# A change to a kernel

A Trainium2 kernel in raw Bass. Each change is traced through the code before it is run; then its result is given, and at the end why.

## The inputs

From the reference program:

~~~python
kernel_name = 'mk_adaln_ffn_d1_seqx_r4_66b874'
~~~

The reference program's inputs, by name, type and shape:

~~~text
x: float32 [4, 512, 512]
cond_2048: float32 [4, 512]
L0_cond_W_emb: float32 [512, 1024]
L0_cond_b_emb: float32 [1024]
L0_cond_g_norm: float32 [512]
L0_cond_W_qkv: float32 [512, 1536]
L0_cond_g_q: float32 [32]
L0_cond_g_k: float32 [32]
L0_cond_W_out: float32 [512, 512]
L0_ffn_ln1_w: float32 [512]
L0_ffn_ln2_w: float32 [512]
L0_ffn_kv_d_w: float32 [512, 128]
L0_ffn_q_d_w: float32 [512, 128]
L0_ffn_k_u_w: float32 [128, 256]
L0_ffn_v_u_w: float32 [128, 512]
L0_ffn_q_u_w: float32 [128, 256]
L0_ffn_rope_k_w: float32 [512, 256]
L0_ffn_rope_q_w: float32 [128, 256]
L0_ffn_o_w: float32 [512, 512]
L0_ffn_sh_gate: float32 [512, 256]
L0_ffn_sh_up: float32 [512, 256]
L0_ffn_sh_down: float32 [256, 512]
L0_ffn_r_gate: float32 [7, 512, 256]
L0_ffn_r_up: float32 [7, 512, 256]
L0_ffn_r_down: float32 [7, 256, 512]
L0_ffn_router_w: float32 [512, 7]
L0_ffn_router_b: float32 [7]
~~~

## The kernel

This version passes the check below. Parts that the changes do not touch are left out, as marked.

~~~python
from contextlib import ExitStack
import math
import numpy as np
import concourse.bass as bass
from concourse import mybir
F32 = mybir.dt.float32
F32R = mybir.dt.float32r
I32 = mybir.dt.int32
ALU = mybir.AluOpType
ACT = mybir.ActivationFunctionType
AX = mybir.AxisListType
P = 128
B, S, D = 4, 512, 512
NT, NC = S // P, D // P
H, DH = 16, 32
RD = DH // 2
LAT = 128
INNER = 256
NE, NR = 8, 7
NI = INNER // P
HPG, NG = P // DH, H * DH // P
SCALE = float(DH) ** -0.5
SCALING = 8.0
EPS_COND, EPS_FFN = 1e-6, 1e-5
NEG = -1e30
MAGIC = 0x5F3759DF
XSTACK = 3 * DH
NSTK = 8
VW = DH + 1
NPR = H // 2
HALF = P // 2
OW = HALF + VW
STEPS_P = 2 * NT
NB = 2 * B
STEPS_H = H * NT
NSTEPS = NB * STEPS_H
LEAD = 14
LAG = 2
GROUP = 4
NX = 2 * GROUP
def phase(k):
    return 1 if k < B else 2
def normalize(j):
    return ([("square", j, t) for t in range(NT)], [("norm", j, n) for n in range(4)], [("scale", j, t) for t in range(NT)])
def before_heads(j):
    keys = [key for part in normalize(j) for key in part] + [("x", j, c) for c in range(NC)]
    for n in range(2 * NT):
        keys += [("qk", j, n)] + ([("hsum", j, n - 1)] if n else [])
    keys += [("hsum", j, 2 * NT - 1)] + [("v", j, t) for t in range(NT)] + [("hnorm", j, n) for n in range(4)]
    for g in range(2):
        keys += [("hscale", j, g, c) for c in "kq"] + [("turn", j, g, c) for c in "kq"]
    return keys
def beside_heads(k):
    i, j, after, at = k - 1, k + 1, k + 2, {}
    def put(steps, keys):
        for m, key in zip(steps, keys):
            at.setdefault(m, []).append(key)
    each = lambda kind, b, n: [(kind, b, x) for x in range(n)]
    turns = lambda b, g: [("turn", b, g, c) for c in "kq"]
    hscales = lambda b, g: [("hscale", b, g, c) for c in "kq"]
    last = j == NB
    if i >= 0:
        put((4,), [("back", i, NPR - 1)])
        put((6,), [("turn_o", i, NC - 1)])
        put((9, 11, 13, 15) if last else (23, 27, 31, 35) if phase(i) == 1 and k < B else (25, 29, 33, 37), each("out", i, NT))
        if phase(i) == 2:
            put((10, 12, 14, 16) if last else (26, 30, 34, 38), each("square2", i, NT))
            put((17, 18, 19, 20) if last else (39, 40, 41, 42), each("norm2", i, 4))
            put((21, 21, 22, 22) if last else (44, 45, 46, 47), each("scale2", i, NT))
            put((23, 25, 27, 29) if last else (49, 51, 53, 55), each("x2", i, NC))
            put((31, 33) if last else (57, 59), each("router", i, 2))
    if k == 0:
        square, norm, scale = normalize(j)
        put((4, 5, 6, 7), square)
        put((8, 8, 9, 9), norm)
        put((10, 10, 11, 11), scale)
        for g, m in ((2, 1), (3, 9)):
            put((m, m + 1), hscales(0, g))
            put((m + 3, m + 5), turns(0, g))
    if j < NB:
        put((12, 13, 15, 16) if k == 0 else (0, 1, 2, 3), each("x", j, NC))
    if j < NB and phase(j) == 1:
        for n, m in enumerate((17, 18, 20, 21, 23, 24, 26, 27) if k == 0 else (3, 5, 7, 11, 13, 15, 19, 21)):
            put((m, m + 2), [("qk", j, n), ("hsum", j, n)])
        put((30, 31, 32, 33) if k == 0 else (24, 25, 26, 27), each("hnorm", j, 4))
        put((26, 30, 33, 39) if k == B - 2 else (39, 47, 55, 61), each("v", j, NT))
        for g in range(NG):
            late = 3 if k == 0 and g == 0 else 0
            put((28, 29) if g == 0 and k else (33, 34) if g == 0 else (30 + 8 * g, 31 + 8 * g), hscales(j, g))
            put((32 + 8 * g + late, 34 + 8 * g + late), turns(j, g))
    elif j < NB:
        put((5, 7), [("kv_d", j), ("q_d", j)])
        for n in range(2 * NT):
            put((9 + 2 * n, 10 + 2 * n), [("qk", j, n), ("rope", j, n)])
        put((27, 31, 35, 39), each("v", j, NT))
        for g in range(NG):
            put((32 + 8 * g, 34 + 8 * g), turns(j, g))
    if after < NB:
        square, norm, scale = normalize(after)
        put((40, 41, 42, 43), square)
        put((44, 45, 46, 47), norm)
        put((51, 52, 53, 54), scale)
    for p in range(NPR - 1):
        put((STEPS_P * p + 12,), [("back", k, p)])
    put((22, 38, 54) if last else (38, 46, 54), each("turn_o", k, NC - 1))
    if k == 0:
        put(range(40, 40 + NC), [("wo1", n) for n in range(NC)])
    if k == B - 2:
        put(range(57, 64), [("w2", n) for n in range(7)])
    if k == B:
        put(range(51, 55), [("wo2", n) for n in range(4)])
    if last:
        put(range(40, 40 + NC + NI), [("ws", n) for n in range(NC + NI)])
    return at
FIRST = before_heads(0)
BESIDE = [beside_heads(k) for k in range(NB)]
LAST = NB - 1
AFTER = [("back", LAST, NPR - 1), ("turn_o", LAST, NC - 1)] + [("out", LAST, t) for t in range(NT)]
AFTER += [("square2", LAST, t) for t in range(NT)] + [("x2", LAST, c) for c in range(NC)] + [("router", LAST, n) for n in range(2)]
def head_step(M):
    k, m = divmod(M, STEPS_H)
    p, n = divmod(m, STEPS_P)
    return k, 2 * p + n % 2, n // 2
def max_turn(M):
    p, m = divmod(M + LEAD - STEPS_P - 1, STEPS_P)
    return p if m == 0 and 0 < p < NB * NPR else None
def loads_at(m):
    if m % STEPS_P:
        return ()
    q = m // STEPS_P + 3
    return (q // NPR, q % NPR),
def pair_done(M):
    m = M - (STEPS_P - 1) - LAG - 1
    return m // STEPS_P if m >= 0 and m % STEPS_P == 0 else None
IN_ORDER = list(FIRST) + [("max", 0)]
for M_ in range(NSTEPS):
    IN_ORDER += [("max", max_turn(M_))] if max_turn(M_) else []
    IN_ORDER += BESIDE[M_ // STEPS_H].get(M_ % STEPS_H, [])
IN_ORDER += AFTER
def numbered(kinds):
    return {key: n for n, key in enumerate(x for x in IN_ORDER if kinds(x))}
RING_NO = numbered(lambda x: x[0] in ("max", "x", "qk", "v", "turn", "kv_d", "q_d", "back", "turn_o", "out", "x2", "router"))
VALUE_NO = numbered(lambda x: x[0] in ("x", "turn") and x[1] < B and x[-1] != "k")
HI_NO = numbered(lambda x: x[0] in ("kv_d", "q_d", "turn_o", "x2") or x[0] in ("x", "turn") and x not in VALUE_NO)
NV = len(VALUE_NO)
NSHARED = B * NT
NROUTED = (2 * B * S - NR) // P + NR
NTILES = NSHARED + NROUTED
EARLY = 12
ROUTED = range(EARLY, EARLY + NROUTED)
SPARE = P
def shared_no(i):
    return i if i < EARLY else i - NROUTED
LAST_EXPERT = NR - 1
EXPERT_ORDER = (0, 1, 3, 2, 4, 5, 6)
SMALL_AT, TILES_AT, TILES_SIZE = 1152, 8160, 24576
WEIGHTS_AT, SBUF_END = TILES_AT + TILES_SIZE, 229344
class Ring:
    def __init__(self, name, sem, banks, no=None):
        self.banks, self.n, self.no = banks, len(banks), no
        self.full = [sem(f"{name}_full{i}") for i in range(self.n)]
        self.free = [sem(f"{name}_free{i}") for i in range(self.n)]
    def item(self, m):
        return self.no[m] if self.no else m
    def bank(self, m):
        return self.banks[self.item(m) % self.n]
    def wait_free(self, eng, m):
        m = self.item(m)
        if m >= self.n:
            eng.wait_ge(self.free[m % self.n], m // self.n)
    def wait_full(self, eng, m):
        m = self.item(m)
        eng.wait_ge(self.full[m % self.n], m // self.n + 1)
    def wait_read(self, eng, m):
        m = self.item(m)
        eng.wait_ge(self.free[m % self.n], m // self.n + 1)
    def filled(self, ins, m):
        ins.then_inc(self.full[self.item(m) % self.n], 1)
    def cleared(self, ins, m):
        ins.then_inc(self.free[self.item(m) % self.n], 1)
def build(nc, x_d, cond_d, wemb_d, bemb_d, gnorm_d, wqkv_d, gq_d, gk_d, wout_d, ln1_d, ln2_d, kvd_d,
          qd_d, ku_d, vu_d, qu_d, rk_d, rq_d, ow_d, gate_d, up_d, down_d, rw_d, rb_d, cos_d, sin_d,
          out_d):
    dram = lambda name, shape: nc.dram_tensor(name, shape, F32, kind="Internal").ap()
# ... lines 185 to 189 left out
    with ExitStack() as ctx:
        sem = lambda name: ctx.enter_context(nc.semaphore(name))
        psum = ctx.enter_context(nc.psum_tensor("psum", [P, 8, 512], F32))
        at = lambda name, where, shape, dt=F32: nc.alloc_sbuf_tensor_at(name, shape, dt, offset=where)
        class Strip:
            def __init__(self, where):
                self.where = where
            def __call__(self, name, shape, dt=F32):
                t = at(name, self.where, shape, dt)
                self.where += -(-math.prod(shape[1:]) * 4 // 32) * 32
                return t
# ... lines 201 to 226 left out
        xth, xtl = tiles("tile_x_hi", [P, 2, NC, P], F32R), tiles("tile_x_lo", [P, 2, NC, P], F32R)
        hth, htl = tiles("tile_h_hi", [P, 2, NI, P], F32R), tiles("tile_h_lo", [P, 2, NI, P], F32R)
        sg, hv = tiles("tile_gate", [P, 2, INNER]), tiles("tile_h", [P, 2, INNER])
        yb = tiles("tile_y", [P, 2, D])
# ... lines 231 to 262 left out
        last_ = Strip(WEIGHTS_AT)
        esh, esl = last_("shared_hi", [P, NC + NI, 512], F32R), last_("shared_lo", [P, NC + NI, 512], F32R)
        es_raw = at("shared_raw", WEIGHTS_AT + 4 * (NC + NI) * 512, [P, NC + NI, 512])
        erh, erl = last_("routed_hi", [P, NR, NC + NI, 512], F32R), last_("routed_lo", [P, NR, NC + NI, 512], F32R)
        ew_size = 4 * (NC + NI) * 512
        er_lo_at = last_.where - NR * ew_size
        ew_raw = [at(f"expert{e}_raw", er_lo_at + e * ew_size, [P, NC + NI, 512]) for e in range(NR)]
        assert rest.where <= last_.where <= SBUF_END
        apart = Strip(er_lo_at - ew_size)
# ... lines 272 to 332 left out
        XB, GB, HB, YB = (4, 5), (2, 3), 6, 7
        X2_SLOT, ROUTER_SLOT, UPTO_SLOT, COUNT_SLOT, TABLE_SLOT = 1, (2, 3), 4, 5, (6, 7)
        STEP_COUNTED, STEP_TABLE = 28, (50, 61)
        SPLIT = [(s, e, h) for e, at_ in zip(EXPERT_ORDER, ((0, 1), (1, 2), (3, 4), (5, 5), (6, 7), (8, 9), (10, 10)))
                 for h, s in enumerate(at_)]
        CONSTANTS, MEMORY = 8, 4
        def before(key, kind):
            return sum(x[0] == kind for x in IN_ORDER[:IN_ORDER.index(key)])
        W2_D, W2_KU, W2_Q, W2_VU = 0, 2048, 2304, 2816
        W2_CUT = [(n * 512, 512) for n in range(6)] + [(3072, 256)]
        def wait_stack(eng, p):
            eng.wait_ge(stack_ld[p % 4], 96 * (p // 4 + 1))
        block = ctx.enter_context(nc.Block())
        @block.sync
        def _(sp):
            def split_no(j, g):
                return NG * j + g + 1
            def store_k(j, g):
                ring.wait_read(sp, ("turn", j, g, "k"))
                if j:
                    for a in range(2):
                        wait_stack(sp, NPR * (j - 1) + 2 * g + a)
                sp.dma_start(split_s[g][:, 2:4], split[:, 2:4, :].bitcast(F32)).then_inc(k_st, 16)
            def store_q(j, g):
                if j < B:
                    sp.wait_ge(v_lo, VALUE_NO["turn", j, g, "q"] + 1)
                else:
                    ring.wait_read(sp, ("turn", j, g, "q"))
                sp.dma_start(split_s[g][:, 0:2], split[:, 0:2, :].bitcast(F32)).then_inc(q_st, 16)
            def load_pair(k, q):
                p = NPR * k + q
                if p >= 4:
                    sk.wait_full(sp, STEPS_P * (p - 4) + STEPS_P - 1)
                src = split_s[q // 2].rearrange("(h p) c t -> p c h t", p=DH)
                heads, at_ = slice(q % 2 * 2, q % 2 * 2 + 2), p % 4 * 2
                for n, (stored, parts) in enumerate(((k_st, (2, 2, 3)), (q_st, (0, 1, 0)))):
                    sp.wait_ge(stored, 16 * split_no(k, q // 2))
                    for role, c in enumerate(parts):
                        sp.dma_start(stack[DH * role:DH * role + DH, 1 - n, at_:at_ + 2, :].bitcast(F32),
                                     src[:, c, heads, :]).then_inc(stack_ld[p % 4], 16)
            def place_rows(p):
                ring.wait_read(sp, ("max", p))
                at_ = p % 4 * 2
                sp.dma_start(stack[XSTACK:XSTACK + 1, 0, at_:at_ + 2, :].bitcast(F32).rearrange("a h (t c) -> a (h t) c", c=P),
                             mrow[DH * (p % 2):DH * (p % 2) + 2 * NT, :].bitcast(F32)).then_inc(rows_ld[p % 2], 16)
            def load_x(j):
                if j:
                    ring.wait_full(sp, ("x", j - 1, NC - 1))
                if j < B:
                    src = x_d[j].rearrange("(t p) n -> p t n", p=P)
                else:
                    src = x1_s[j - B]
                    sp.wait_ge(y1_st, 16 * (j - B + 1))
                sp.dma_start(xt[:, :, :], src).then_inc(x_ld, 16)
            def store_x1(i):
                for t in (NT - 2, NT - 1):
                    ring.wait_read(sp, ("out", i, t))
                sp.dma_start(x1_s[i], yt[:, :, :]).then_inc(y1_st, 16)
            def load_residuals(i):
                if i > B:
                    ring.wait_full(sp, ("x2", i - 1, NC - 1))
                    sp.wait_ge(x2_st, 16 * (i - B))
                    sp.wait_ge(acc_st, 16 * (i - B))
                else:
                    sp.wait_ge(y1_st, 16 * B)
                sp.dma_start(yt[:, :, :], x_d[i - B].rearrange("(t p) n -> p t n", p=P)).then_inc(r_ld, 16)
                sp.dma_start(res[:, :, :], x1_s[i - B]).then_inc(r_ld, 16)
            def store_acc(i):
                sp.wait_ge(acc_ok, NT * (i - B + 1))
                sp.dma_start(by_batch(acc_s)[i - B], yt[:, :, :]).then_inc(acc_st, 16)
            def store_x2(i):
                sp.wait_ge(h_n, NT * (i - B + 1))
                sp.dma_start(by_batch(x2_s)[i - B], res[:, :, :]).then_inc(x2_st, 16)
            sp.dma_start(vrow[0:16, :], cond_d.rearrange("b (c p) -> (b c) p", p=P)).then_inc(v_ld, 16)
            for row, rows, src in ((16, 8, bemb_d), (24, 4, gnorm_d), (28, 4, ln1_d)):
                sp.dma_start(vrow[row:row + rows, :], src.rearrange("(c p) -> c p", p=P)).then_inc(v_ld, 16)
            for row, src in ((32, gq_d), (33, gk_d)):
                sp.dma_start(vrow[row:row + 1, :].rearrange("a (h d) -> a h d", d=DH),
                             src.rearrange("(a d) -> a d", a=1).unsqueeze(1).broadcast_to([1, HPG, DH])).then_inc(v_ld, 16)
            load_x(0)
            for n in range(2):
                sp.dma_start(wemb[:, 2 * n:2 * n + 2, :],
                             wemb_d.rearrange("(k p) n -> p k n", p=P)[:, 2 * n:2 * n + 2]).then_inc(wemb_ld, 16)
            for c in range(NC):
                sp.dma_start(w1_raw[:, c, :], wqkv_d[c * P:(c + 1) * P, :]).then_inc(w1_ld[c // 2], 16)
            sp.dma_start(rope[:, 0], cos_d.rearrange("(t p) r -> p t r", p=P)).then_inc(v2_ld, 16)
            sp.dma_start(rope[:, 1], sin_d.rearrange("(t p) r -> p t r", p=P)).then_inc(v2_ld, 16)
            sp.dma_start(rwt[:, :, 0:NR], rw_d.rearrange("(c p) e -> p c e", p=P)).then_inc(v2_ld, 16)
            sp.dma_start(rb[:, 0:NR], rb_d.rearrange("(a e) -> a e", a=1).broadcast_to([P, NR])).then_inc(v2_ld, 16)
            sp.dma_start(o1_raw[:, :, :], wout_d.rearrange("(c p) n -> p c n", p=P)).then_inc(o1_ld, 16)
            sp.wait_ge(c_ok, CONSTANTS)
            for t_ in (acc_s, x2_s):
                sp.dma_start(t_[B * S:, :], oh[:, 0, :].bitcast(F32)).then_inc(spare_set, 16)
            for g in range(2):
                store_k(0, g)
                store_q(0, g)
                for a in range(2):
                    load_pair(0, 2 * g + a)
            load_x(1)
            place_rows(0)
            for k in range(NB):
                i, j = k - 1, k + 1
                for m in range(STEPS_H):
                    if max_turn(k * STEPS_H + m) is not None:
                        place_rows(max_turn(k * STEPS_H + m))
                    if i >= B and m == (0 if k == LAST else 12):
                        load_residuals(i)
                    for next_, q in loads_at(m):
                        if k + next_ < NB and (k or m):
                            load_pair(k + next_, q)
                    if m == (20 if k == 0 else 4) and k + 2 < NB:
                        load_x(k + 2)
                    if i >= 0 and phase(i) == 1 and m == 44:
                        store_x1(i)
                    if i >= 0 and phase(i) == 2 and m == (20 if k == LAST else 44):
                        store_acc(i)
                    if i >= 0 and phase(i) == 2 and m == (28 if k == LAST else 52):
                        store_x2(i)
                    for key in BESIDE[k].get(m, ()):
                        if key[0] == "turn":
                            {"k": store_k, "q": store_q}[key[3]](*key[1:3])
                    if k == B - 2 and m == 44:
                        ring.wait_full(sp, ("v", B - 1, NT - 1))
                        fc = lambda w: w.rearrange("(c p) n -> p c n", p=P)
                        for to, width, src in ((0, 128, kvd_d), (128, 128, qd_d), (256, 256, rk_d)):
                            sp.dma_start(w2_raw[:, 0:2048].rearrange("p (c n) -> p c n", c=NC)[:, :, to:to + width],
                                         fc(src)).then_inc(w2_ld, 16)
                        for to, width, src in ((W2_KU, 256, ku_d), (W2_Q, 256, qu_d), (W2_Q + 256, 256, rq_d),
                                               (W2_VU, 512, vu_d)):
                            sp.dma_start(w2_raw[:, to:to + width], src).then_inc(w2_ld, 16)
                    if k == B and m == 44:
                        ring.wait_full(sp, ("out", B - 1, NT - 1))
                        sp.dma_start(o2_raw[:, :, :], ow_d.rearrange("(c p) n -> p c n", p=P)).then_inc(o2_ld, 16)
                        sp.dma_start(ln2row[:, :], ln2_d.rearrange("(a n) -> a n", a=1).broadcast_to([P, D])).then_inc(o2_ld, 16)
                    if k == NB - 1 and m == 36:
                        ring.wait_full(sp, ("v", LAST, NT - 1))
                        for to, src in ((0, gate_d), (INNER, up_d)):
                            sp.dma_start(es_raw[:, 0:NC, to:to + INNER],
                                         src[0].rearrange("(c p) i -> p c i", p=P)).then_inc(es_ld, 16)
                        sp.dma_start(es_raw[:, NC:, :], down_d[0].rearrange("(c p) i -> p c i", p=P)).then_inc(es_ld, 16)
            load_residuals(LAST)
            def load_rows(i):
                u = shared_no(i)
                if i >= 2:
                    sp.wait_ge(t_mm, i - 1)
                sp.dma_start(xg[:, i % 2, :], x2_s[u * P:(u + 1) * P, :]).then_inc(xg_ld[i % 2], 16)
            def load_acc(i):
                u = shared_no(i)
                if i in (ROUTED.stop, ROUTED.stop + 1):
                    for q in range(2):
                        sp.wait_ge(y_added[q], 16 * (NROUTED // 2))
                elif i >= 2:
                    sp.wait_ge(y_st[i % 2], 16 * (u // 2))
                sp.dma_start(yb[:, i % 2, :], acc_s[u * P:(u + 1) * P, :]).then_inc(acc_ld[i % 2], 16)
            def store(i):
                u = shared_no(i)
                sp.wait_ge(y_out, i + 1)
                sp.dma_start((acc_s if i < EARLY else out_rows)[u * P:(u + 1) * P, :], yb[:, i % 2, :])\
                    .then_inc(y_st[i % 2], 16)
            for i in range(2):
                sp.wait_ge(x2_st, 16 * (B - 1))
                load_rows(i)
            sp.wait_ge(pv_mm, NSTEPS)
            sp.wait_ge(acc_st, 16 * (B - 1))
            for i in range(2):
                load_acc(i)
            for i in range(2, 4):
                load_rows(i)
            store_acc(LAST)
            for s in range(EARLY):
                if s + 4 < EARLY:
                    load_rows(s + 4)
                if 2 <= s + 1 < EARLY:
                    load_acc(s + 1)
                store(s)
                if s == 0:
                    store_x2(LAST)
            late = range(ROUTED.stop, NTILES)
            for i in late:
# ... lines 512 to 522 left out
        def _(pe):
            def three(out, lhs, rhs):
                n = len(lhs)
                for i, ((ah, al), (bh, bl)) in enumerate(zip(lhs, rhs)):
                    nc.tensor.matmul(out, ah, bh, start=(i == 0), stop=False)
                    nc.tensor.matmul(out, al, bh, start=False, stop=False)
                    last = nc.tensor.matmul(out, ah, bl, start=False, stop=(i == n - 1))
                return last
            def turn(key, src):
                ring.wait_free(pe, key)
                for t in range(NT):
                    last = nc.tensor.transpose(psum[:, ring.bank(key), t * P:(t + 1) * P], src(t), ident[:, :])
                ring.filled(last, key)
            def product(key, lhs, rhs):
                ring.wait_free(pe, key)
                n = rhs[0][0].shape[-1]
                ring.filled(three(psum[:, ring.bank(key), 0:n], lhs, rhs), key)
            def chans():
                return [(xh[:, c, :], xl[:, c, :]) for c in range(NC)]
            def tokens(t):
                return [(xh[:, c, t * P:(t + 1) * P], xl[:, c, t * P:(t + 1) * P]) for c in range(NC)]
            def o_tokens(t):
                return [(oh[:, c, t * P:(t + 1) * P], ol[:, c, t * P:(t + 1) * P]) for c in range(NC)]
            def w1(at_, n):
                return [(w1h[:, c, at_:at_ + n], w1l[:, c, at_:at_ + n]) for c in range(NC)]
            def w2(at_, n):
                return w2h[:, at_:at_ + n], w2l[:, at_:at_ + n]
            def w2d(at_, n):
                return [w2(W2_D + c * 512 + at_, n) for c in range(NC)]
            def latent(n, t):
                return kqh[:, n, t * P:(t + 1) * P], kql[:, n, t * P:(t + 1) * P]
            def beside(key):
                kind, j, *at_ = key
                if kind == "x":
                    c, = at_
                    if c == 0:
                        pe.wait_ge(x_n, NT * (j + 1))
                    turn(key, lambda t: xt[:, t, c * P:(c + 1) * P])
                elif kind == "kv_d":
                    for c in (NC - 2, NC - 1):
                        ring.wait_read(pe, ("x", j, c))
                    if j == B:
                        pe.wait_ge(w2_lo, len(W2_CUT))
                    product(key, w2d(0, P), chans())
                elif kind == "q_d":
                    product(key, w2d(P, P), chans())
                elif kind == "qk":
# ... lines 570 to 576 left out
                    elif c == 0:
                        if t == 0:
                            for x in ("kv_d", "q_d"):
                                ring.wait_read(pe, (x, j))
                        product(key, [latent(1, t)], [w2(W2_Q, 512)])
# ... lines 582 to 585 left out
                elif kind == "v":
# ... lines 587 to 589 left out
                    else:
                        product(key, [latent(0, t)], [w2(W2_VU, 512)])
                elif kind == "turn":
                    g, c = at_
                    if j < B:
                        pe.wait_ge(h_sc, 2 * NG * j + 2 * g + (1 if c == "k" else 2))
                    elif g == 0 and c == "k":
                        pe.wait_ge(rot_add, 2 * NT * (j - B + 1))
                    col = (D if c == "k" else 0) + g * P
                    turn(key, lambda t: qk[:, t, col:col + P])
                elif kind == "back":
                    p, = at_
                    o.wait_read(pe, NPR * j + p)
                    ring.wait_free(pe, key)
                    for t in range(NT):
                        last = nc.tensor.transpose(psum[:, ring.bank(key), t * P:t * P + OW],
                                                   ev[0:OW, p % 2, t * P:(t + 1) * P], ident[0:OW, 0:OW])
                    ring.filled(last, key)
                elif kind == "turn_o":
                    c, = at_
                    for p in (2 * c, 2 * c + 1):
                        ring.wait_read(pe, ("back", j, p))
                    turn(key, lambda t: oc[:, c % 2, t, :])
                elif kind == "out":
                    t, = at_
                    if t == 0:
                        for c in (NC - 2, NC - 1):
                            ring.wait_read(pe, ("turn_o", j, c))
                        if j == 0:
                            pe.wait_ge(o1_lo, NC)
# ... lines 620 to 622 left out
                    product(key, o_tokens(t), [(wo[:, c, :], wl_[:, c, :]) for c in range(NC)])
                elif kind == "x2":
                    c, = at_
                    if c == 0:
                        pe.wait_ge(h_n, NT * (j - B + 1))
                    turn(key, lambda t: res[:, t, c * P:(c + 1) * P])
                elif kind == "router":
                    if at_[0] == 0:
                        for c in (NC - 2, NC - 1):
                            ring.wait_read(pe, ("x2", j, c))
                        if j == B:
                            pe.wait_ge(rw_lo, 1)
                        ring.wait_free(pe, key)
                        last = three(psum[0:NE, ring.bank(key), :], [(rwh[:, c, :], rwl[:, c, :]) for c in range(NC)], chans())
                    else:
                        ring.wait_read(pe, ("router", j, 0))
                        ring.wait_free(pe, key)
                        for t in range(NT):
# ... lines 641 to 643 left out
            def scores(M):
                k, h, t = head_step(M)
                if M % STEPS_P == 0:
                    wait_stack(pe, M // STEPS_P)
                sq.wait_free(pe, M)
                causal = phase(k) == 2
                n = (t + 1) * P if causal else S
                bank = sq.bank(M)
# ... lines 652 to 657 left out
            def turn_max(p):
                key = ("max", p)
                ring.wait_free(pe, key)
                for m in (STEPS_P - 2, STEPS_P - 1):
                    sq.wait_read(pe, STEPS_P * p + m)
                ring.filled(nc.tensor.transpose(psum[0:2 * NT, ring.bank(key), 0:P], nmax[:, p % 2, :], ident[:, :]), key)
            def scores_t(M):
                k, h, t = head_step(M)
                if M % STEPS_P == 0:
                    p = M // STEPS_P
                    pe.wait_ge(rows_ld[p % 2], 16 * (p // 2 + 1))
                sk.wait_free(pe, M)
                causal = phase(k) == 2
                lo = t * P if causal else 0
                bank = sk.bank(M)
# ... lines 673 to 678 left out
            def pv(M):
                k, h, t = head_step(M)
                p, side = M // STEPS_P, h % 2 * HALF
                if M % STEPS_P == 0:
                    o.wait_free(pe, p)
                if M % STEPS_H == 0:
                    for n in (NT - 2, NT - 1):
                        ring.wait_read(pe, ("v", k, n))
                sk.wait_read(pe, M)
                lo = t * P if phase(k) == 2 else 0
                nc.tensor.matmul(psum[side:side + VW, o.bank(p), lo:S], vals[k % 2][:, t, h, :], probs[:, M % NX, lo:S],
                                 start=(t == 0), stop=(t == NT - 1)).then_inc(pv_mm, 1)
# ... lines 691 to 708 left out
            for M in range(NSTEPS + LAG):
                if M + LEAD < NSTEPS:
                    scores(M + LEAD)
                if M < NSTEPS:
                    if max_turn(M) is not None:
                        turn_max(max_turn(M))
                    scores_t(M)
                if (M - LAG) % GROUP == GROUP - 1 and M > LAG:
                    for n in range(GROUP):
                        pv(M - LAG - GROUP + 1 + n)
                if M < NSTEPS:
                    for key in BESIDE[M // STEPS_H].get(M % STEPS_H, ()):
                        if key in RING_NO:
                            beside(key)
# ... lines 723 to 736 left out
            def weight(i, n, c):
                if i not in ROUTED:
                    return (esh, esl)[n][:, c, :]
                return (erh, erl)[n][:, bass.ds(expert[i], 1), c, :].rearrange("p a n -> p (a n)")
            def gate_up(i, half):
                q = i % 2
                if half == 0:
                    if i == 0:
                        pe.wait_ge(es_lo, NC + NI)
                    if i == EARLY:
                        pe.wait_ge(er_lo, 3 * NR)
# ... lines 748 to 763 left out
            def turn_h(i):
                q = i % 2
                pe.wait_ge(h_v, i + 1)
                if i >= 2:
                    pe.wait_ge(h_lo, i - 1)
                elif i == 0:
                    sq.wait_read(pe, NSTEPS - 3)
                for n in range(NI):
                    last = nc.tensor.transpose(psum[:, HB, (q * NI + n) * P:(q * NI + n + 1) * P],
                                               hv[:, q, n * P:(n + 1) * P], ident[:, :])
                last.then_inc(h_mm, 1)
            def down(i):
# ... lines 776 to 779 left out
                else:
                    o.wait_read(pe, NB * NPR - 1)
                for n in range(NI):
                    out = psum[:, YB, :]
                    nc.tensor.matmul(out, hth[:, q, n, :], weight(i, 0, NC + n), start=(n == 0), stop=False)
                    nc.tensor.matmul(out, htl[:, q, n, :], weight(i, 0, NC + n), start=False, stop=False)
                    last = nc.tensor.matmul(out, hth[:, q, n, :], weight(i, 1, NC + n), start=False, stop=(n == NI - 1))
                last.then_inc(y_mm, 1)
            def routing(s):
                if s == X2_SLOT:
                    for c in range(NC):
                        beside(("x2", LAST, c))
                elif s in ROUTER_SLOT:
                    beside(("router", LAST, ROUTER_SLOT.index(s)))
                elif s == UPTO_SLOT:
                    pe.wait_ge(lg_ok, B)
# ... lines 796 to 805 left out
                elif s in TABLE_SLOT:
                    k = TABLE_SLOT.index(s)
                    pe.wait_ge(g_step, STEP_TABLE[k])
                    for j in range(B * NT):
                        last = nc.tensor.matmul(psum[:, 1, P:P + 2 * NROUTED], onehot[:, j, :],
                                                load[:, j].rearrange("p a n -> p (a n)"),
                                                start=(k == 0 and j == 0), stop=(k == 1 and j == B * NT - 1))
                    last.then_inc(g_mm_r, 1)
            tile_turn(0)
# ... lines 815 to 831 left out
        def _(act):
            def copy(out, src):
                return nc.scalar.activation(out, src, ACT.Copy)
            def bank_of(key):
                ring.wait_full(act, key)
                return psum[:, ring.bank(key), :]
            def hi_of(key, out):
                copy(out, bank_of(key)).then_inc(hi_ok, 1)
            def hi_of_value(key, out):
                n = VALUE_NO[key]
                act.wait_ge(v_ok, n + 1)
                copy(out, vs[:, n % 2, :]).then_inc(v_hi, 1)
            def beside(key):
                kind, j, *at_ = key
                if kind == "square":
# ... lines 847 to 850 left out
                    act.wait_ge(x_sq, NT * j + t)
                    act.wait_ge(h_sq, before(key, "square2"))
                    act.wait_ge(lg_ok, before(key, "router") // 2)
                    nc.scalar.activation(junk[:, :], xt[:, t, :], ACT.Square, accum_out=sst[:, t:t + 1]).then_inc(x_sq, 1)
                elif kind == "square2":
                    t, = at_
                    ring.wait_read(act, ("out", j, t))
# ... lines 858 to 864 left out
                elif kind == "x":
# ... lines 866 to 868 left out
                    else:
                        hi_of(key, xh[:, c, :])
                elif kind == "x2":
                    c, = at_
                    hi_of(key, xh[:, c, :])
                elif kind == "kv_d":
                    hi_of(key, kqh[:, 0, :])
                elif kind == "q_d":
# ... lines 877 to 910 left out
            def max_rows(p):
                key = ("max", p)
                ring.cleared(copy(mrow[DH * (p % 2):DH * (p % 2) + 2 * NT, :], bank_of(key)[0:2 * NT, 0:P]), key)
            def pair_out(p):
                act.wait_ge(pv_mm, STEPS_P * (p + 1))
                if p >= 2:
                    ring.wait_full(act, ("back", *divmod(p - 2, NPR)))
                o.cleared(copy(ev[0:OW, p % 2, :], psum[0:OW, o.bank(p), :]), p)
            def weights(key):
# ... lines 920 to 969 left out
            def load_expert(n):
                e = EXPERT_ORDER[n]
                if n >= 2:
                    act.wait_ge(er_ld[n % 2], 48 * (n // 2))
                for at_, src in ((0, gate_d), (INNER, up_d)):
                    act.dma_start(ew_raw[e][:, 0:NC, at_:at_ + INNER],
                                  src[1 + e].rearrange("(c p) i -> p c i", p=P)).then_inc(er_ld[n % 2], 16)
                act.dma_start(ew_raw[e][:, NC:, :],
                              down_d[1 + e].rearrange("(c p) i -> p c i", p=P)).then_inc(er_ld[n % 2], 16)
            def split_expert(n, e, c):
                act.wait_ge(er_ld[n % 2], 48 * (n // 2 + 1))
                nc.scalar.activation(erh[:, e, 2 * c:2 * c + 2, :], ew_raw[e][:, 2 * c:2 * c + 2, :],
                                     ACT.Copy).then_inc(er_hi, 1)
            def hi_of_x(i):
                act.wait_ge(t_mm, i + 1)
                if i >= 2:
                    act.wait_ge(g_mm, i - 1)
                nc.scalar.activation(xth[:, i % 2].rearrange("p c t -> p (c t)"), psum[:, XB[i % 2], :],
                                     ACT.Copy).then_inc(x_hi, 1)
            def silu(i):
                act.wait_ge(g_mm, i + 1)
                if i >= 2:
                    act.wait_ge(h_v, i - 1)
                nc.scalar.activation(sg[:, i % 2, :], psum[:, GB[i % 2], 0:INNER], ACT.Silu).then_inc(g_silu, 1)
            def hi_of_h(i):
                act.wait_ge(h_mm, i + 1)
                if i >= 2:
                    act.wait_ge(y_mm, i - 1)
                q = i % 2
                nc.scalar.activation(hth[:, q].rearrange("p n t -> p (n t)"), psum[:, HB, q * INNER:(q + 1) * INNER],
                                     ACT.Copy).then_inc(h_hi, 1)
# ... lines 1001 to 1058 left out
            def lo_of_value(key, hi, out):
                n = VALUE_NO[key]
                pool.wait_ge(v_hi, n + 1)
                nc.gpsimd.tensor_tensor(out, vs[:, n % 2, :], hi.bitcast(F32), ALU.subtract).then_inc(v_lo, 1)
# ... lines 1063 to 1133 left out
            def split_expert(n, e):
                for c in range(3):
                    pool.wait_ge(er_hi, 3 * n + c + 1)
                    nc.gpsimd.tensor_tensor(erl[:, e, 2 * c:2 * c + 2, :], ew_raw[e][:, 2 * c:2 * c + 2, :],
                                            erh[:, e, 2 * c:2 * c + 2, :].bitcast(F32), ALU.subtract).then_inc(er_lo, 1)
            def gather(i):
                r = ROUTED.index(i)
                pool.wait_ge(t_mm, i - 1)
                nc.gpsimd.indirect_dma_start(xg[:, i % 2, :], None, x2_s[:, :],
                                             bass.IndirectOffsetOnAxis(ap=row_of[:, r:r + 1], axis=0))\
                    .then_inc(xg_got[i % 2], 16)
            def scatter(i):
                r = ROUTED.index(i)
                pool.wait_ge(y_out, i + 1)
                if r == 0:
                    for q in range(2):
                        pool.wait_ge(y_st[q], 16 * (EARLY // 2))
                else:
                    pool.wait_ge(y_added[(r - 1) % 2], 16 * ((r - 1) // 2 + 1))
                nc.gpsimd.indirect_dma_start(acc_s[:, :], bass.IndirectOffsetOnAxis(ap=row_of[:, r:r + 1], axis=0),
                                             yb[:, i % 2, :], None, compute_op=ALU.add).then_inc(y_added[r % 2], 16)
# ... lines 1155 to 1170 left out
        def _(dve):
            class Chain:
                def __init__(self, s):
                    self.s, self.n = s, 0
                def __call__(self, ins):
                    self.n += 1
                    ins.then_inc(self.s, 1)
                    dve.wait_ge(self.s, self.n)
            V = nc.vector
            link = Chain(step)
            def rsqrt_part(k, x, y, t, mean, eps):
                if k == 0:
                    link(V.tensor_scalar(x, x, mean, eps, ALU.mult, ALU.add))
                    link(V.tensor_scalar(y.bitcast(I32), x.bitcast(I32), 1, None, ALU.logical_shift_right))
                    link(V.tensor_scalar(y.bitcast(I32), y.bitcast(I32), -1, MAGIC, ALU.mult, ALU.add))
                else:
                    link(V.scalar_tensor_tensor(out=t, in0=y, scalar=-0.5, in1=y, op0=ALU.mult, op1=ALU.mult))
                    link(V.tensor_tensor(t, t, x, ALU.mult))
                    link(V.scalar_tensor_tensor(out=y, in0=t, scalar=1.5, in1=y, op0=ALU.add, op1=ALU.mult))
            def lo_of(key, hi, out):
                dve.wait_ge(hi_ok, HI_NO[key] + 1)
                ring.cleared(V.tensor_tensor(out, psum[:, ring.bank(key), :], hi.bitcast(F32), ALU.subtract), key)
            def value(key, s1, s2):
                n = VALUE_NO[key]
                ring.wait_full(dve, key)
                if n >= 2:
                    dve.wait_ge(v_lo, n - 1)
                src = psum[:, ring.bank(key), :]
                if s2 is None:
                    V.tensor_scalar(vs[:, n % 2, :], src, s1, None, ALU.mult).then_inc(v_ok, 1)
                else:
                    V.tensor_scalar(vs[:, n % 2, :], src, s1, s2, ALU.mult, ALU.add).then_inc(v_ok, 1)
                dve.wait_ge(v_ok, n + 1)
                dve.sem_inc(ring.free[RING_NO[key] % 2], 1)
# ... lines 1205 to 1314 left out
            def maximum(M):
                k, h, t = head_step(M)
                sq.wait_full(dve, M)
                n = (t + 1) * P if phase(k) == 2 else S
                c = h % 2 * NT + t
                sq.cleared(V.tensor_reduce(nmax[:, M // STEPS_P % 2, c:c + 1], psum[:, sq.bank(M), 0:n], AX.X, ALU.max,
                                           negate=True), M)
# ... lines 1322 to 1365 left out
            def lo_of_x(i):
                dve.wait_ge(x_hi, i + 1)
                V.tensor_tensor(xtl[:, i % 2].rearrange("p c t -> p (c t)"), psum[:, XB[i % 2], :],
                                xth[:, i % 2].rearrange("p c t -> p (c t)").bitcast(F32), ALU.subtract).then_inc(x_lo, 1)
            def hidden(i):
                q = i % 2
                dve.wait_ge(g_silu, i + 1)
                if i >= 2:
                    dve.wait_ge(h_mm, i - 1)
                V.tensor_tensor(hv[:, q, :], psum[:, GB[q], INNER:], sg[:, q, :], ALU.mult).then_inc(h_v, 1)
            def lo_of_h(i):
                q = i % 2
                dve.wait_ge(h_hi, i + 1)
                V.tensor_tensor(htl[:, q].rearrange("p n t -> p (n t)"), psum[:, HB, q * INNER:(q + 1) * INNER],
                                hth[:, q].rearrange("p n t -> p (n t)").bitcast(F32), ALU.subtract).then_inc(h_lo, 1)
# ... lines 1381 to 1395 left out
            def over_tokens(a, n):
                return a.unsqueeze(1).broadcast_to([P, B * NT, n])
            def over_last(a, n):
                return a.unsqueeze(2).broadcast_to([P, B * NT, n])
# ... lines 1400 to 1431 left out
            def weigh():
                glink(V.tensor_tensor(wsum[:, 0, :], best[:, 0, :], best[:, 1, :], ALU.add))
                glink(V.reciprocal(wsum[:, 1, :], wsum[:, 0, :]))
                glink(V.scalar_tensor_tensor(out=wtop[:, :, :], in0=best[:, :, :], scalar=1.0 / SCALING,
                                            in1=wsum[:, 1, :].unsqueeze(1).broadcast_to([P, 2, B * NT]),
                                            op0=ALU.mult, op1=ALU.mult))
# ... lines 1438 to 1456 left out
            def fill_tables(k):
                if k:
                    dve.wait_ge(g_mm_r, 3)
                glink(V.tensor_tensor(hit[:, :, :], over_tokens(upto[:, 0:NROUTED], NROUTED),
                                     over_last(part[:, 0, k, :], NROUTED), ALU.is_equal))
                glink(V.tensor_tensor(load[:, :, 0, :], hit[:, :, :], over_last(tok1[:, :], NROUTED), ALU.mult))
                glink(V.tensor_tensor(load[:, :, 1, :], hit[:, :, :], over_last(wtop[:, k, :], NROUTED), ALU.mult))
                glink(V.tensor_tensor(onehot[:, :, :], over_tokens(upto[:, :], P), over_last(part[:, 1, k, :], P),
                                     ALU.is_equal))
                return glink.n
            def experts_of_tiles():
                n_ = upto[:, 0:NROUTED]
                glink(V.tensor_scalar(ef[:, :], n_, ends[1][:, 8:9], None, ALU.is_ge))
                for e in range(1, NR - 1):
                    glink(V.scalar_tensor_tensor(out=ef[:, :], in0=n_, scalar=ends[1][:, 8 + e:9 + e], in1=ef[:, :],
                                                op0=ALU.is_ge, op1=ALU.add))
                glink(V.tensor_copy(expert_of[:, :], ef[:, :]))
            def read_tables():
                dve.wait_ge(g_mm_r, 4)
                tok = psum[:, 1, P:P + NROUTED]
                glink(V.tensor_scalar(rtmp[:, :], tok, 0.0, spare1[:, 0:1], ALU.is_equal, ALU.mult))
                glink(V.tensor_tensor(rf[:, :], tok, rtmp[:, :], ALU.add))
                glink(V.tensor_scalar(row_of[:, :], rf[:, :], -1.0, None, ALU.add))
                glink(V.tensor_copy(w_of[:, :], psum[:, 1, P + NROUTED:P + 2 * NROUTED]))
                dve.sem_inc(routed, 1)
# ... lines 1482 to 1515 left out
_INS = ['x', 'cond_2048', 'L0_cond_W_emb', 'L0_cond_b_emb', 'L0_cond_g_norm', 'L0_cond_W_qkv', 'L0_cond_g_q',
# ... lines 1517 to 1519 left out
def rope_tables():
    half = RD // 2
    freq = (1.0 / np.float32(10000.0) ** (np.arange(0, RD, 2, dtype=np.float32) / np.float32(RD))).astype(np.float32)
    ang = np.outer(np.arange(S, dtype=np.float32), freq).astype(np.float32)
    cos, sin = np.cos(ang), np.sin(ang)
    return (np.concatenate([cos, cos], 1).astype(np.float32), np.concatenate([-sin, sin], 1).astype(np.float32))
def kernel(**inputs):
# ... lines 1527 to 1536 left out
    for name in _INS:
        a = np.ascontiguousarray(data[name])
        arrays[f"in_{name}_dram"] = a
        args.append(nc.dram_tensor(f"in_{name}_dram", a.shape, mybir.dt.from_np(a.dtype), kind="ExternalInput").ap())
    args.append(nc.dram_tensor("out_dram", (B, S, D), F32, kind="ExternalOutput").ap())
# ... lines 1542 to 1545 left out
~~~

## The check

Each version is built for the chip and then run in the instruction-level simulator with its race detector on. The run must end, and the outputs must be finite and agree with the reference within bounds. A version can fail by a data race, a semaphore race, a deadlock, NaN or inf, wrong values, a read of memory that it has not written, or a refusal by the build. The simulator fills memory that was never written with NaN and refuses most reads of bytes that still belong to an earlier tile.

## Change 1, to the kernel above

~~~diff
--- before.py
+++ after.py
@@ -58,38 +58,36 @@
     each = lambda kind, b, n: [(kind, b, x) for x in range(n)]
     turns = lambda b, g: [("turn", b, g, c) for c in "kq"]
     hscales = lambda b, g: [("hscale", b, g, c) for c in "kq"]
-    last = j == NB
     if i >= 0:
-        put((4,), [("back", i, NPR - 1)])
-        put((6,), [("turn_o", i, NC - 1)])
-        put((9, 11, 13, 15) if last else (23, 27, 31, 35) if phase(i) == 1 and k < B else (25, 29, 33, 37), each("out", i, NT))
+        put((5,), [("back", i, NPR - 1)])
+        put((8,), [("turn_o", i, NC - 1)])
+        put((23, 27, 31, 35) if phase(j) == 1 else (25, 29, 33, 37), each("out", i, NT))
         if phase(i) == 2:
-            put((10, 12, 14, 16) if last else (26, 30, 34, 38), each("square2", i, NT))
-            put((17, 18, 19, 20) if last else (39, 40, 41, 42), each("norm2", i, 4))
-            put((21, 21, 22, 22) if last else (44, 45, 46, 47), each("scale2", i, NT))
-            put((23, 25, 27, 29) if last else (49, 51, 53, 55), each("x2", i, NC))
-            put((31, 33) if last else (57, 59), each("router", i, 2))
+            put((26, 30, 34, 38), each("square2", i, NT))
+            put((39, 40, 41, 42), each("norm2", i, 4))
+            put((43, 44, 45, 46), each("scale2", i, NT))
+            put((47, 49, 51, 53), each("x2", i, NC))
+            put((55, 59), each("router", i, 2))
     if k == 0:
         square, norm, scale = normalize(j)
         put((4, 5, 6, 7), square)
         put((8, 8, 9, 9), norm)
         put((10, 10, 11, 11), scale)
+        put((12, 13, 15, 16), each("x", j, NC))
         for g, m in ((2, 1), (3, 9)):
             put((m, m + 1), hscales(0, g))
             put((m + 3, m + 5), turns(0, g))
-    if j < NB:
-        put((12, 13, 15, 16) if k == 0 else (0, 1, 2, 3), each("x", j, NC))
     if j < NB and phase(j) == 1:
         for n, m in enumerate((17, 18, 20, 21, 23, 24, 26, 27) if k == 0 else (3, 5, 7, 11, 13, 15, 19, 21)):
             put((m, m + 2), [("qk", j, n), ("hsum", j, n)])
         put((30, 31, 32, 33) if k == 0 else (24, 25, 26, 27), each("hnorm", j, 4))
-        put((26, 30, 33, 39) if k == B - 2 else (39, 47, 55, 61), each("v", j, NT))
+        put((26, 30, 33, 39) if k == B - 2 else (39, 47, 55, 59), each("v", j, NT))
         for g in range(NG):
             late = 3 if k == 0 and g == 0 else 0
             put((28, 29) if g == 0 and k else (33, 34) if g == 0 else (30 + 8 * g, 31 + 8 * g), hscales(j, g))
             put((32 + 8 * g + late, 34 + 8 * g + late), turns(j, g))
     elif j < NB:
-        put((5, 7), [("kv_d", j), ("q_d", j)])
+        put((2, 5), [("kv_d", j), ("q_d", j)])
         for n in range(2 * NT):
             put((9 + 2 * n, 10 + 2 * n), [("qk", j, n), ("rope", j, n)])
         put((27, 31, 35, 39), each("v", j, NT))
@@ -100,17 +98,17 @@
         put((40, 41, 42, 43), square)
         put((44, 45, 46, 47), norm)
         put((51, 52, 53, 54), scale)
-    for p in range(NPR - 1):
-        put((STEPS_P * p + 12,), [("back", k, p)])
-    put((22, 38, 54) if last else (38, 46, 54), each("turn_o", k, NC - 1))
+        put((60, 61, 62, 63), each("x", after, NC))
+    put(range(13, 64, STEPS_P), each("back", k, NPR - 1))
+    put((38, 46, 57), each("turn_o", k, NC - 1))
     if k == 0:
         put(range(40, 40 + NC), [("wo1", n) for n in range(NC)])
     if k == B - 2:
         put(range(57, 64), [("w2", n) for n in range(7)])
     if k == B:
-        put(range(51, 55), [("wo2", n) for n in range(4)])
-    if last:
-        put(range(40, 40 + NC + NI), [("ws", n) for n in range(NC + NI)])
+        put(range(59, 63), [("wo2", n) for n in range(4)])
+    if k == NB - 1:
+        put(range(50, 50 + NC + NI), [("ws", n) for n in range(NC + NI)])
     return at
 FIRST = before_heads(0)
 BESIDE = [beside_heads(k) for k in range(NB)]
@@ -435,23 +433,23 @@
                 for m in range(STEPS_H):
                     if max_turn(k * STEPS_H + m) is not None:
                         place_rows(max_turn(k * STEPS_H + m))
-                    if i >= B and m == (0 if k == LAST else 12):
-                        load_residuals(i)
+                    for key in BESIDE[k].get(m - 2, ()):
+                        if key[0] == "turn":
+                            {"k": store_k, "q": store_q}[key[3]](*key[1:3])
                     for next_, q in loads_at(m):
                         if k + next_ < NB and (k or m):
                             load_pair(k + next_, q)
-                    if m == (20 if k == 0 else 4) and k + 2 < NB:
+                    if i >= B and m == 14:
+                        load_residuals(i)
+                    if m == (22 if k == 0 else 6) and k + 2 < NB:
                         load_x(k + 2)
-                    if i >= 0 and phase(i) == 1 and m == 44:
+                    if i >= 0 and phase(i) == 1 and m == 46:
                         store_x1(i)
-                    if i >= 0 and phase(i) == 2 and m == (20 if k == LAST else 44):
+                    if i >= 0 and phase(i) == 2 and m == 46:
                         store_acc(i)
-                    if i >= 0 and phase(i) == 2 and m == (28 if k == LAST else 52):
+                    if i >= 0 and phase(i) == 2 and m == 54:
                         store_x2(i)
-                    for key in BESIDE[k].get(m, ()):
-                        if key[0] == "turn":
-                            {"k": store_k, "q": store_q}[key[3]](*key[1:3])
-                    if k == B - 2 and m == 44:
+                    if k == B - 2 and m == 46:
                         ring.wait_full(sp, ("v", B - 1, NT - 1))
                         fc = lambda w: w.rearrange("(c p) n -> p c n", p=P)
                         for to, width, src in ((0, 128, kvd_d), (128, 128, qd_d), (256, 256, rk_d)):
@@ -460,11 +458,11 @@
                         for to, width, src in ((W2_KU, 256, ku_d), (W2_Q, 256, qu_d), (W2_Q + 256, 256, rq_d),
                                                (W2_VU, 512, vu_d)):
                             sp.dma_start(w2_raw[:, to:to + width], src).then_inc(w2_ld, 16)
-                    if k == B and m == 44:
+                    if k == B and m == 54:
                         ring.wait_full(sp, ("out", B - 1, NT - 1))
                         sp.dma_start(o2_raw[:, :, :], ow_d.rearrange("(c p) n -> p c n", p=P)).then_inc(o2_ld, 16)
                         sp.dma_start(ln2row[:, :], ln2_d.rearrange("(a n) -> a n", a=1).broadcast_to([P, D])).then_inc(o2_ld, 16)
-                    if k == NB - 1 and m == 36:
+                    if k == NB - 1 and m == 38:
                         ring.wait_full(sp, ("v", LAST, NT - 1))
                         for to, src in ((0, gate_d), (INNER, up_d)):
                             sp.dma_start(es_raw[:, 0:NC, to:to + INNER],
~~~

### Trace

**1. The hunks.**
- `beside_heads`, old-batch work: `back` 7 moves 4→5 and `turn_o` 3 moves 6→8. `out`, `square2`, `norm2`, `scale2`, `x2` and `router` lose their early timings in the last batch. Touches `oc`, `oh/ol`, `yt`, `res`, `xh/xl` and the ring banks.
- `x(1)` stays at 12..16 of k=0. Every later `x(after)` goes to 60..63 of the batch before. Touches `xh/xl`, `xt`, `vs`.
- The last `v` moves 61→59; `kv_d`, `q_d` move to 2, 5. Touches `vals`, `kqh/kql`.
- `back` moves to 13+8p and `turn_o` to 38, 46, 57. `wo2` moves to 59..62 and `ws` to 50..55.
- SP: stores of `turn` run at `m - 2` and before the pair loads. Other loads and stores shift by two or more steps. Touches `split_s`, `k_st`, `q_st`, `stack_ld`, `x_ld`, `y1_st`, `acc_st`, `x2_st`, `o2_ld`, `es_ld`.

**2. Is every key scheduled exactly once?** `range(13, 64, 8)` is 13, 21, 29, 37, 45, 53, 61, seven entries, and `each("back", k, 7)` gives p=0..6. p=7 is at step 5 of k+1, or in `AFTER` for LAST. `turn_o` 0..2 pair with three steps, and c=3 follows at step 8. `x`: j=1 from k=0, j=2..7 from k=0..5 through `after < NB`, and j=0 from FIRST. There is no gap or duplicate. `ws` is `range(50, 56)`, six entries; `wo2` is four entries.

**3. Ring numbers.** `RING_NO`, `HI_NO` and `VALUE_NO` are rebuilt from `IN_ORDER`, which uses the same `BESIDE` lists as PE. Around k=1, step 59, PE does `max`, then `v(2,3)`, then `x(3,0)` at 60, `x(3,1)` and `back 6` at 61, and `x(3,2)`, `x(3,3)`. The insertion order at 61 puts `x` before `back` on every reader of the list. The full consumer loops of ACT, DVE and Pool are left out; the printed numbering has no constant tied to old steps.

**4. Does x(after) overwrite `xh/xl` too early?** For phase 1, `v(j,3)` reads `tokens(t)` at step 59 and the new `x` turn begins at 60. For k=2, `v(3,·)` ends at 39 and `x(4)` starts at 60. For phase 2, `x2` fills at 47..53, and `router` reads `chans()` at 55, its second part running at 59. The next `x` comes after both. The writer waits for `ring.wait_full(act, key)`, which the new transpose on PE raises. The Trainium skill's TensorE page states that matmuls start and complete in program order, so the old readers are finished by then. DVE's low part waits for `hi_ok`. On the value path, DVE itself waits for the ring's full before `v_ok`, then ACT and Pool follow. Closed on both paths.

**5. Are the values in `xh/xl` there for their reader?** `kv_d` at step 2 still does `ring.wait_read(pe, ("x", j, c))` for c=2, 3. These were filled at 62 and 63, three steps before instead of two, so a wait on a lagging DVE is looser. `kv_d(4)` also waits `w2_lo` 7; `w2` keys end at 63 of k=2. `q_d` follows at 5, and `x2` of the same k overwrites only from 47. The phase 1 `qk` wait lines are left out, but the first `qk` now has `x` done four steps before rather than in the same step.

**6. `xt`.** `x(2,0)` at 60 of k=0 waits `x_n >= 12`; scales run at 51..54 and need `load_x(2)`, issued at SP m=22. `load_x` waits for `x(1,3)`, at step 16. For k=1, `load_x(3)` at m=6 waits for `x(2,3)`, step 63 of k=0. For k=2, `load_x(4)` needs `y1_st >= 16`, from `store_x1(0)` at k=1, m=46. For k=5, `load_x(7)` needs 64, from `store_x1(3)` at k=4. No cycle arises.

**7. `oc` and `oh`.** `turn_o` 1 at 46 waits for `back` 2, 3 (29, 37); `turn_o` 2 at 57 waits for 4, 5 (45, 53); `turn_o` 3 at step 8 waits for 6 (61) and 7 (5). Slot reuse: `back` 4 at 45 is after `turn_o` 0 at 38; `back` 6 at 61 is after `turn_o` 1; the next `back` 0 at 13 is after 57, and `back` 2 at 29 is after 8. `oh[:,0]` is rewritten by `turn_o` 0 at 38, one step after the latest `out` at 37. PE order closes these through `ring.filled`.

**8. `ev` and the O banks.** `pair_done` gives pair p at 8p+10 and `back` p is at 8p+13. `pair_out(p)` waits for `back(p-2)` at 8p-3, earlier in PE order. Delaying `back` by one step forms no loop.

**9. SP stores against pair loads.** k=0, m=8: pair 4 needs group 2. Its K turn at 4 is stored at m=6 and its Q turn at 6 is stored at m=8. The store loop is now above `load_pair`, so `q_st` is raised by a DMA already issued. Had the old order stayed, SP would have waited on its own later store; the move prevents this. m=24: group 3 (12, 14) is stored at 14, 16. m=40: pair 8 needs batch 1 group 0, turns at 35, 37, stored at 37, 39. The last turn, at 58, is stored at 60, so no key falls beyond `m - 2 = 61`. `store_k(1,0)` waits for pairs 0, 1, long issued.

**10. Can SP hold PE up for ever?** `place_rows` at m≡3 feeds PE at the next multiple of 8. A store at m waits for a PE turn at m-2. At k=7, `store_acc` at 46 waits for `acc_ok`, from `out` at 37 at the latest, before `place_rows` at 51. `store_x2` at 54 waits for `h_n`, from `scale2` by 46. `load_pair` at m=48 is needed by `scores` only at PE step 58. `x2` waits for `h_n` one step after `scale2`, the distance the old last batch had (22→23). Closed on the printed waits.

**11. Residuals and stores.** `load_residuals(4)` at k=5, m=14 waits `y1_st >= 64`, from k=4. `load_residuals(6)` at k=7 waits for `x2(5,3)`, `x2_st` 32 and `acc_st` 32, all issued in k=6 or before; `out` starts at 25. `load_residuals(LAST)` after the loop waits for `x2(6,3)` at step 53 and both stores at 48, issued at m=46 and 54. `load_rows` then finds `x2_st` 48.

**12. Weights.** `o2_raw` is loaded at m=54 after `out(3,3)` full and split at 59..62; first use is k=5, step 25. `es_raw` is loaded at m=38 after `v(LAST,3)`; `ws` starts at 50. Could `ws` destroy what the now later `x2(6)` and `router(6)` use? `AFTER` runs the same kinds for LAST, after `ws`, so those buffers must be live past it. The `weights` body is left out.

**13. Shared norm state.** `norm2` at 39..42 beside `square` at 40..43 is the old timing for middle batches. `scale2` at 43..46 is earlier than before, against `norm` at 44..47, so less overlap. `square` still waits with recomputed `before` counts; routers it counts ended in the previous k. The last batch has no `square`.

**14. Weighing.** No step found an unordered access or a circular wait. The riskiest new access is `x(after)` writing `xh/xl` at step 60, right behind `v` or `router` at 59. It is closed by `ring.wait_full(act, key)`, or on the value path by DVE's wait for the ring's full before `v_ok`, with PE completing in order. The Q store at m=8 is closed by the moved store loop. What remains is the left-out loops of ACT, DVE and Pool. The forecast is a pass.

Verdict before the run: it passes the check (chance of passing: 83 in 100).

### Result

The version passed the check. It also gave the right result on a Trainium2 chip.

## Why change 1 passed

A near version deadlocked:

~~~text
DeadlockException: Deadlock detected!
simulate(): machine quiescent with 8 timeline(s) still parked — deadlock:
  Core 0: SP waits for an instruction of its own.
  Core 0: SP is stuck at I-236 (DMACopy, kernel.py:369): split_q_stored (Sem145) is 32 and must be >= 48. SP I-240 (DMACopy, kernel.py:359) would add 16, but comes 3 instructions after this wait, on the same engine; 29 more instructions would add to it.
  Core 0: ACT is stuck at I-12287 (EventSemaphore, just before kernel.py:832): split_q_stored (Sem145) is 32 and must be >= 48. SP I-240 (DMACopy, kernel.py:359) would add 16, but comes 3 instructions after I-236, where SP is stuck; 29 more instructions would add to it.
[cut]
~~~

From that version to this one:

~~~diff
--- before.py
+++ after.py
@@ -434,4 +434,7 @@
                     if max_turn(k * STEPS_H + m) is not None:
                         place_rows(max_turn(k * STEPS_H + m))
+                    for key in BESIDE[k].get(m - 2, ()):
+                        if key[0] == "turn":
+                            {"k": store_k, "q": store_q}[key[3]](*key[1:3])
                     for next_, q in loads_at(m):
                         if k + next_ < NB and (k or m):
@@ -439,7 +442,4 @@
                     if i >= B and m == 14:
                         load_residuals(i)
-                    for key in BESIDE[k].get(m - 2, ()):
-                        if key[0] == "turn":
-                            {"k": store_k, "q": store_q}[key[3]](*key[1:3])
                     if m == (22 if k == 0 else 6) and k + 2 < NB:
                         load_x(k + 2)
~~~

The riskiest place is SP's single program order at k=0, m=8. There `loads_at(8)` gives pair 4, whose group 2 needs `split_no(0, 2)` = 3, so `sp.wait_ge(stored, 16 * split_no(k, q // 2))` asks for 48 of both `k_st` and `q_st`. The group 2 Q turn is at step 6, and `BESIDE[k].get(m - 2, ())` now stores it at m=8, the step of the load. This version runs that loop above `load_pair`, so the third `store_q` is issued before the wait.

The near version ran the loop below `load_pair` and `load_residuals`. Its `k_st` wait could pass, because the K turn at step 4 was stored at m=6. The Q wait could not: the message shows SP at I-236 with `split_q_stored` at 32, needing 48, and the adding I-240 behind it on SP. ACT waits for the same store.

The kernel before the change also had its store loop below `load_pair`. It was protected by storing at `BESIDE[k].get(m, ())`, so the Q store was issued at m=6, before m=8.

The deciding rule, that an engine cannot pass a wait met only by its own later instruction, comes from the message and the printed order.

The trace in hindsight. The forecast was right. Step 9 decided it: it found the Q store at m=8 meeting the pair 4 load, and said that the old order would make SP wait on its own later store, as the near run shows.

Step 13 is false in "routers it counts ended in the previous k". The last `square` keys are at steps 40..43 of k=5, and the first router key is at step 55 of k=5, so the router count is 0 for every `square`.

Steps 5, 12 and 14 met left-out bodies. The result settles for the simulator the doubt about `ws` and the left-out ACT, DVE and Pool loops. The chip run shows a right result.

To carry over. When stores and loads on one queue are moved by a few steps, find each step where a store and a load waiting for it now coincide, and check that the store is issued first within that step.
